# A change to a kernel

A Trainium2 kernel in raw Bass. Each change is traced through the code before it is run; then its result is given, and at the end why.

## The inputs

From the reference program:

~~~python
kernel_name = 'mk_flamingo_gated_d1_seqx_r8_a9c8e6'
~~~

The reference program's inputs, by name, type and shape:

~~~text
x: float32 [16, 128, 256]
ctx_2048: float32 [16, 128, 256]
g_xattn: float32 [1]
g_ffn: float32 [1]
L0_xattn_Wq: float32 [256, 256]
L0_xattn_Wk: float32 [256, 256]
L0_xattn_Wv: float32 [256, 256]
L0_ffn_wq_gate: int32 [704, 256]
L0_ffn_s_gate: float32 [704]
L0_ffn_wq_up: int32 [704, 256]
L0_ffn_s_up: float32 [704]
L0_ffn_wq_down: int32 [256, 704]
L0_ffn_s_down: float32 [256]
~~~

## The kernel

This version passes the check below. Parts that the changes do not touch are left out, as marked.

~~~python
from contextlib import ExitStack
import concourse.bass as bass
from concourse import mybir
ALU = mybir.AluOpType
ACT = mybir.ActivationFunctionType
AX = mybir.AxisListType
F32 = mybir.dt.float32
F32R = mybir.dt.float32r
F16 = mybir.dt.float16
I32 = mybir.dt.int32
P = 128
HD = 8
# ... lines 13 to 22 left out
BLOCK = 32
SLOTW = HD + 1
HEADS_PER_OCTET = 8
def build_program(nc, x, ctx, g_xattn, g_ffn, Wq, Wk, Wv, wq_gate, s_gate, wq_up, s_up, wq_down, s_down, out):
    B, S, D = x.shape
    HID = wq_gate.shape[0]
    H = D // HD
    KC = D // P
    NJ = -(-HID // P)
    LAST = HID - (NJ - 1) * P
# ... lines 33 to 35 left out
    TOK = 2 * S
    assert S == P and D == 2 * P and H == 32 and B % 2 == 0 and NJ == 6
    def rows(j):
        return P if j < NJ - 1 else LAST
# ... lines 40 to 43 left out
    RUNS = tuple((w0 * HD, w1 * HD, count * HD, step * HD)
# ... lines 45 to 47 left out
    PREP = {"ffn2": 0, "ffn3": 1, "ffn4": 2, "ffn5": 3, "turn2": 4, "y0": 5, "y1": 6, "ffn0": 7, "ffn1": 8}
    NBANK = 3
# ... lines 50 to 60 left out
    def use(p, task):
        pos = TASKS.index(task)
        q = p if isinstance(p, int) else FIRST_STEADY
        n = sum(exists(i, t) for i in range(FIRST, q + 1) for k, t in enumerate(TASKS)
# ... lines 65 to 69 left out
    with ExitStack() as stack:
        def sb(name, shape, dt=F32):
            return stack.enter_context(nc.sbuf_tensor(name, shape, dt))
        def sem(name):
            return stack.enter_context(nc.semaphore(name))
        x_all = sb("x_all", [P, B, D])
        ctx_sb = sb("ctx_sb", [P, 2, D])
        w_raw = sb("w_raw", [P, 3, KC, D])
        w_hi = sb("w_hi", [P, KC, 3 * D], F32R)
        w_lo = sb("w_lo", [P, KC, 3 * D], F32R)
        gu_int = sb("gu_int", [P, 2, NJ, D], I32)
        dn_int = sb("dn_int", [P, KC, HID], I32)
        gu_raw = sb("gu_raw", [P, 2, NJ, D])
        dn_raw = sb("dn_raw", [P, KC, HID])
        gu_hi = sb("gu_hi", [P, NJ, 2, KC, P], F32R)
        gu_lo = sb("gu_lo", [P, NJ, 2, KC, P], F32R)
        dn_hi = sb("dn_hi", [P, NJ, D], F32R)
        dn_lo = sb("dn_lo", [P, NJ, D], F32R)
# ... lines 88 to 92 left out
        scales = sb("scales", [P, 3, NJ])
        half_gate = sb("half_gate", [P, NJ])
        down_scale = sb("down_scale", [P, D])
# ... lines 96 to 105 left out
        xn = sb("xn", [P, 2, D])
        x1n = sb("x1n", [P, 2, D])
        x_root = [sb(f"x_root_{part}", [P, B]) for part in ("in", "y", "xy", "v", "p")]
        root = [sb(f"root_{part}", [P, 2 * H + 1]) for part in ("in", "y", "xy", "v", "p")]
# ... lines 110 to 112 left out
        squares = sb("squares", [P, 2 * D])
# ... lines 114 to 123 left out
        attn = sb("attn", [P, D])
        x2_hi = sb("x2_hi", [P, KC, TOK], F32R)
        x2_lo = sb("x2_lo", [P, KC, TOK], F32R)
        tanh_g = sb("tanh_g", [P, 2, TOK])
        silu2 = sb("silu2", [P, 2, TOK])
        hidden = sb("hidden", [P, 3, TOK])
        h_hi = sb("h_hi", [P, NJ, TOK], F32R)
        h_lo = sb("h_lo", [P, NJ, TOK], F32R)
        y_sb = sb("y_sb", [P, 2, D])
        score_ps = [stack.enter_context(nc.psum_tensor(f"score_ps{i}", [P, HEADS_PER_OCTET, P], F32)) for i in range(2)]
        pv_ps = stack.enter_context(nc.psum_tensor("pv_ps", [P, 512], F32))
        bank = [stack.enter_context(nc.psum_tensor(f"bank{i}", [P, 512], F32)) for i in range(NBANK)]
# ... lines 136 to 157 left out
        drained = [sem(f"drained{i}") for i in range(NBANK)]
# ... lines 159 to 173 left out
        squares_ready = sem("squares_ready")
        sums_ready = sem("sums_ready")
        unit_ready = sem("unit_ready")
        qk_hi_ready = sem("qk_hi_ready")
        qk_lo_ready = sem("qk_lo_ready")
        qk_parts_ready = sem("qk_parts_ready")
        scores_ready = sem("scores_ready")
        probs_ready = sem("probs_ready")
        pv_done = sem("pv_done")
        o_turned_ready = sem("o_turned_ready")
        inv_den_ready = sem("inv_den_ready")
        x1_ready = sem("x1_ready")
        x2_hi_ready = sem("x2_hi_ready")
        tanh_g_ready = sem("tanh_g_ready")
        silu2_ready = sem("silu2_ready")
        h_hi_ready = sem("h_hi_ready")
        h_lo_ready = sem("h_lo_ready")
        y_scaled = sem("y_scaled")
        last_y_scaled = sem("last_y_scaled")
        result_ready = sem("result_ready")
        def tile_of(b):
            if isinstance(b, int):
                return x_all[:, b, :]
            return x_all[:, bass.ds(b, 1), :].rearrange("p a d -> p (a d)")
        def dram_tile(t, b):
            if isinstance(b, int):
                return t[b]
            return t[bass.ds(b, 1)].rearrange("a s d -> (a s) d")
        def w_transposed(m):
            return score_ps[m % 2][:, 0:4, :] if m < 2 else score_ps[0][:, 4:8, :]
        def head_view(n, part):
            per, first, count = ((3, 0, 8), (2, 24, 4))[part]
            return bass.AP(v_blocks, (n * H + first) * BLOCK,
                           [[2 * H * BLOCK, P], [per * BLOCK, count], [BLOCK + SLOTW, per], [1, HD]])
        def w_run(w, m, run_of):
            _, at, count, _ = RUNS[run_of]
            return bass.AP(w, m * D + at, [[KC * 3 * D, P], [3 * D, KC], [4 * HD, 4], [1, count]])
        def w_psum_run(m, run_of):
# ... lines 212 to 217 stand in the diff
            with eng.Fori(FIRST_STEADY, LAST_STEADY + 1) as p:
                iteration(p)
            for p in range(LAST_STEADY + 1, PAIRS + 2):
                iteration(p)
        def here(p, task):
            return exists(p, task) if isinstance(p, int) else True
        def has_tile(p, b):
            return 0 <= b < B if isinstance(p, int) else True
        def ending(p):
            return isinstance(p, int) and p >= PAIRS - 1
        def has_roots(p, b):
            return -2 <= b <= B if isinstance(p, int) else True
        block = stack.enter_context(nc.Block())
        @block.sync
        def _(sp):
            sp.dma_start(x_all[:, 0, :], x[0]).then_inc(x_loaded[0], 16)
            sp.dma_start(w_raw[:, 0, :, :], Wq.rearrange("(c p) d -> p c d", p=P)).then_inc(w_loaded[0], 16)
            sp.dma_start(ctx_sb[:, 0, :], ctx[0]).then_inc(ctx_loaded[0], 16)
            for c, w in enumerate((Wk, Wv)):
                both = w.rearrange("(p two) d -> p two d", two=2)
                sp.dma_start(w_raw[:, 1:3, c, :], both).then_inc(w_loaded[1], 16)
            sp.dma_start(x_all[:, 1:4, :], x[1:4].rearrange("b p d -> p b d")).then_inc(x_loaded[1], 16)
            sp.dma_start(ctx_sb[:, 1, :], ctx[1]).then_inc(ctx_loaded[1], 16)
            sp.dma_start(gates[:, 0:1], g_xattn.rearrange("(a d) -> a d", a=1).to_broadcast([P, 1])).then_inc(small_loaded, 16)
            sp.dma_start(gates[:, 1:2], g_ffn.rearrange("(a d) -> a d", a=1).to_broadcast([P, 1])).then_inc(small_loaded, 16)
            sp.dma_start(down_scale[:], s_down.rearrange("(a d) -> a d", a=1).to_broadcast([P, D])).then_inc(small_loaded, 16)
            full = (NJ - 1) * P
            for k, s in enumerate((s_gate, s_up)):
                with nc.allow_non_contiguous_dma(reason="704 scales, one to a partition"):
                    sp.dma_start(scales[:, k, 0:NJ - 1], s[0:full].rearrange("(j p) -> p j", p=P)).then_inc(small_loaded, 16)
                sp.dma_start(scales[0:LAST, k, NJ - 1:NJ], s[full:HID].rearrange("(p j) -> p j", j=1)).then_inc(small_loaded, 16)
            for k, w in enumerate((wq_gate, wq_up)):
                sp.dma_start(gu_int[:, k, 0:NJ - 1, :], w[0:full, :].rearrange("(j p) d -> p j d", p=P)).then_inc(ffn_w_loaded, 16)
                sp.dma_start(gu_int[0:LAST, k, NJ - 1, :], w[full:HID, :]).then_inc(ffn_w_loaded, 16)
            sp.dma_start(dn_int[:], wq_down.rearrange("(c p) h -> p c h", p=P)).then_inc(ffn_w_loaded, 16)
            sp.dma_start(x_all[:, 4:B, :], x[4:B].rearrange("b p d -> p b d")).then_inc(x_loaded[2], 16)
            def iteration(p):
                for e in range(2):
# ... lines 256 to 258 left out
                        sp.dma_start(ctx_sb[:, e, :], dram_tile(ctx, b + 4)).then_inc(ctx_loaded[e], 16)
                    if isinstance(p, int) and p == 0 and e == 1:
                        sp.wait_ge(w_max_steps, 6)
                        sp.dma_start(weight_max_row[:], weight_max[:, 5:6]).then_inc(w_max_row_loaded, 16)
                    if e == 1 and (not isinstance(p, int) or p >= 2):
                        for k in range(2):
                            done = 2 * (p - 2) + k
                            sp.wait_ge(result_ready, done + 3)
                            sp.dma_start(dram_tile(out, done), tile_of(done)).then_inc(stored, 16)
            run(sp, iteration)
            sp.wait_ge(stored, 16 * B)
        @block.gpsimd
        def _(pool):
            nc.gpsimd.memset(ident[:], 0.0).then_inc(ident_zeroed, 1)
            pool.wait_ge(ident_zeroed, 1)
            nc.gpsimd.affine_select(out=ident[:], in_=ident[:], compare_op=ALU.not_equal, fill=1.0, base=0,
                                    pattern=[[-1, P]], channel_multiplier=1).then_inc(ident_ready, 1)
            pool.wait_ge(ident_ready, 1)
            nc.gpsimd.tensor_copy(ident16[:], ident[:]).then_inc(ident16_ready, 1)
            nc.gpsimd.memset(v_blocks[:], 0.0).then_inc(v_zeroed, 1)
            pool.wait_ge(v_zeroed, 1)
            for e in range(2):
                v = v_blocks[:, e, 0:24 * BLOCK].rearrange("p (t c) -> p t c", c=3 * BLOCK)
                for i in range(3):
                    nc.gpsimd.memset(v[:, :, i * (BLOCK + SLOTW) + HD:i * (BLOCK + SLOTW) + HD + 1], 1.0)
                w = v_blocks[:, e, 24 * BLOCK:].rearrange("p (t c) -> p t c", c=2 * BLOCK)
                for i in range(2):
                    nc.gpsimd.memset(w[:, :, i * (BLOCK + SLOTW) + HD:i * (BLOCK + SLOTW) + HD + 1], 1.0)
                last = nc.gpsimd.memset(w[:, :, 3 * SLOTW - 1:3 * SLOTW], 1.0)
            last.then_inc(v_ready_ones, 1)
            nc.gpsimd.memset(y_sb[:, 0, :], 0.0).then_inc(result_ready, 1)
            nc.gpsimd.memset(y_sb[:, 1, :], 0.0).then_inc(result_ready, 1)
            def split_qk(p, e):
                b = 2 * p + e
                if not has_tile(p, b + 2):
                    return
                pool.wait_ge(qk_hi_ready, b + 3)
                nc.gpsimd.tensor_tensor(qk_parts[:, :, 1, :], qk_unit[:], qk_parts[:, :, 0, :],
                                        ALU.subtract).then_inc(qk_lo_ready, 1)
# ... lines 298 to 306 stand in the diff
                    k, n = use(p, f"out{e}")
                    pool.wait_ge(drained[k], n)
                    nc.gpsimd.tensor_tensor(tile_of(b), tile_of(b), attn[:], ALU.add).then_inc(x1_ready, 1)
            def add_y(p, e):
                if isinstance(p, int) and p == PAIRS + 1:
                    return
                done = 2 * (p - 2) + e
                k, n = use(p, f"y{e}")
                pool.wait_ge(drained[k], n)
                nc.gpsimd.tensor_tensor(y_sb[:, e, :], y_sb[:, e, :], down_scale[:], ALU.mult).then_inc(y_scaled, 1)
                pool.wait_ge(y_scaled, done + 1)
                nc.gpsimd.tensor_tensor(tile_of(done), tile_of(done), y_sb[:, e, :], ALU.add).then_inc(result_ready, 1)
            def qk_norm(p, e):
                b = 2 * p + e
                if not has_tile(p, b + 2):
                    return
                pool.wait_ge(root_steps, (ROOT_STEPS + 1) * (b + 3))
                k, m = use(p, f"qk{e}")
                pool.wait_ge(drained[k], m)
                if since(b, -1):
                    pool.wait_ge(qk_lo_ready, b + 2)
                nc.gpsimd.tensor_tensor(qk_unit[:], qk_raw[:], root_y[:, 0:2 * H].unsqueeze(2).to_broadcast([P, 2 * H, HD]),
                                        ALU.mult).then_inc(unit_ready, 1)
            def real(p, task):
                return here(p, task) and not (isinstance(p, int) and p == 0)
            def split_chunks(p, q, chunks):
                if real(p, f"ffn{chunks[0]}"):
                    for j in chunks:
                        split_hidden(p, q, j)
            def iteration(p):
                add_attention(p, 0)
                split_chunks(p - 1, 1, (0, 1))
                qk_norm(p, 0)
                split_chunks(p, 2, (2,))
                split_qk(p, 0)
                split_chunks(p, 2, (3, 4, 5))
                add_attention(p, 1)
                qk_norm(p, 1)
                split_qk(p, 1)
# ... lines 346 to 350 left out
        def _(act):
            def upper_weight(m):
                act.wait_ge(w_turned, m + 1)
                if m == 2:
                    nc.scalar.copy(w_hi[:, :, m * D:(m + 1) * D], w_transposed(m).rearrange("p (k a) n -> p k (a n)", k=KC)
                                   ).then_inc(w_hi_ready, 1)
                    return
                for run_of in range(len(RUNS)):
                    last = nc.scalar.copy(w_run(w_hi, m, run_of), w_psum_run(m, run_of))
                last.then_inc(w_hi_ready, 1)
            def convert_gate_up():
                act.wait_ge(minus_ready, 1)
                act.wait_ge(ffn_w_loaded, 16 * 5)
                for k in range(2):
                    nc.scalar.activation(gu_raw[:, k, 0:NJ - 1, :], gu_int[:, k, 0:NJ - 1, :], ACT.Identity,
                                         bias=minus_zero_point[:])
                    nc.scalar.activation(gu_raw[0:LAST, k, NJ - 1, :], gu_int[0:LAST, k, NJ - 1, :], ACT.Identity,
                                         bias=minus_zero_point[0:LAST, :])
# ... lines 369 to 380 left out
            def drain_pv(p, e):
                b = 2 * p + e
                if has_tile(p, b - 1):
                    act.wait_ge(pv_done, OCTETS * b)
                    nc.scalar.copy(o_turned[:, 1 - e, :], pv_ps[:, 0:3 * P]).then_inc(o_turned_ready, 1)
            def drain_v(p, e):
# ... lines 387 to 395 left out
                src = bank[k][:, 0:24 * HD].rearrange("p (t i d) -> p t i d", i=3, d=HD)
                nc.scalar.activation(head_view(n, 0), src, ACT.Identity, scale=tanh_gates[:, 0:1])
                src = bank[k][:, 24 * HD:D].rearrange("p (t i d) -> p t i d", i=2, d=HD)
                nc.scalar.activation(head_view(n, 1), src, ACT.Identity, scale=tanh_gates[:, 0:1]).then_inc(drained[k], 1)
            def turn_hi(p, e):
                b = 2 * p + e
                if has_tile(p, b + 2):
                    k, m = use(p, f"turn{e}")
                    act.wait_ge(filled[k], m)
                    nc.scalar.copy(xc_hi[:, e, :, :].rearrange("p a n -> p (a n)"), bank[k][:]).then_inc(xc_hi_ready, 1)
            def stack_keys(p, e):
                b = 2 * p + e
                if has_tile(p, b + 1):
                    k, m = use(p, f"stackk{e}")
                    act.wait_ge(filled[k], m)
                    nc.scalar.copy(k_stack[:, 1 - e, :, :].rearrange("p g n -> p (g n)"),
                                   bank[k][:].bitcast(F16)).then_inc(drained[k], 1)
            def square(p, e):
                b = 2 * p + e
                if has_tile(p, b + 2):
# ... lines 416 to 419 left out
                    nc.scalar.activation(squares[:], bank[k][:], ACT.Square).then_inc(squares_ready, 1)
            def copy_qk(p, e):
                b = 2 * p + e
                if has_tile(p, b + 2):
# ... lines 424 to 427 left out
                    nc.scalar.copy(qk_raw[:].rearrange("p h d -> p (h d)"), bank[k][:]).then_inc(drained[k], 1)
            def normalize(p, e):
# ... lines 430 to 432 left out
                if isinstance(b, int):
                    batch = 1 + [b < last for first, last in BATCHES].index(True)
                    act.wait_ge(x_bias_ready, batch)
                    one = slice(b, b + 1)
# ... lines 437 to 447 left out
                act.wait_ge(x1_bias_ready, b + 1)
                if since(b, 2):
                    k, m = use(p if e else p - 1, "turn2")
                    act.wait_ge(filled[k], m)
                nc.scalar.activation(x1n[:, 1 - e, :], tile_of(b), ACT.Identity, bias=x1_bias[:], scale=root_y[:, 2 * H:]).then_inc(x1n_ready, 1)
            def drain_y(p, e):
                task = f"y{e}"
                if not here(p, task):
                    return
                k, m = use(p, task)
                if isinstance(p, int) and p == 0:
                    prep(task, k, m)
                    return
                if isinstance(p, int) and p == PAIRS + 1:
                    return
                done = 2 * (p - 2) + e
                act.wait_ge(filled[k], m)
                act.wait_ge(result_ready, done + 1)
                nc.scalar.copy(y_sb[:, e, :], bank[k][:, 0:D]).then_inc(drained[k], 1)
            def tanh_chunk(p, q, j):
                task = f"ffn{j}"
                if not here(p, task):
                    return
                k, m = use(p, task)
                if isinstance(p, int) and p == 0:
                    prep(task, k, m)
                    return
                n = NJ * (p - q) + j
                act.wait_ge(filled[k], m)
                if isinstance(n, int) and n == 0:
                    act.wait_ge(scale_steps, 2)
                if since(n, 2):
                    act.wait_ge(silu2_ready, n - 1)
                r = rows(j)
                nc.scalar.activation(tanh_g[0:r, j % 2, :], bank[k][0:r, 0:TOK], ACT.Tanh,
                                     scale=half_gate[0:r, j:j + 1]).then_inc(tanh_g_ready, 1)
            def upper(p, q, j):
                task = f"ffn{j}"
# ... lines 486 to 505 stand in the diff
                    return
                k, m = use(p, "turn2")
                if isinstance(p, int) and p == 0:
                    prep("turn2", k, m)
                    return
                act.wait_ge(filled[k], m)
                nc.scalar.copy(x2_hi[:].rearrange("p c n -> p (c n)"), bank[k][:]).then_inc(x2_hi_ready, 1)
            def begin(p):
                first = isinstance(p, int) and p == FIRST
                drain_pv(p, 0)
                exp_octet(p, 0, 0)
                turn_hi(p, 0)
                if first:
                    upper_weight(2)
                    act.wait_ge(small_loaded, 16 * 7)
                    nc.scalar.activation(tanh_gates[:], gates[:], ACT.Tanh).then_inc(tanh_ready, 1)
                exp_octet(p, 0, 1)
                drain_v(p, 0)
                if not first:
                    normalize(p, 0)
                upper(p - 1, 1, 0)
                if isinstance(p, int) and p == PAIRS + 1:
                    tanh_chunk(p, 2, 2)
                upper(p - 1, 1, 1)
                stack_keys(p, 0)
            def iteration(p):
                first = isinstance(p, int) and p == FIRST
                square(p, 0)
                exp_octet(p, 0, 2)
                copy_qk(p, 0)
                if first:
                    normalize(p, 0)
                if not (isinstance(p, int) and p == PAIRS + 1):
                    tanh_chunk(p, 2, 2)
                tanh_chunk(p, 2, 3)
                exp_octet(p, 0, 3)
                upper(p, 2, 2)
                if isinstance(p, int) and p == PAIRS - 1:
# ... lines 544 to 590 left out
        def _(dve):
# ... lines 592 to 594 left out
            def root_chain(buffers, cols, count, before, first=1, last=ROOT_STEPS):
                r_in, y, xy, v, q = (b[:, cols] for b in buffers)
                stt = nc.vector.scalar_tensor_tensor
                steps = (
                    lambda: stt(out=xy, in0=r_in, scalar=-1.0, in1=y, op0=ALU.mult, op1=ALU.mult),
                    lambda: stt(out=v, in0=xy, scalar=1.0, in1=y, op0=ALU.mult, op1=ALU.mult),
                    lambda: stt(out=y, in0=v, scalar=3 * START_SCALE ** 2, in1=y, op0=ALU.add, op1=ALU.mult),
                    lambda: stt(out=xy, in0=r_in, scalar=1.0, in1=y, op0=ALU.mult, op1=ALU.mult),
                    lambda: stt(out=v, in0=xy, scalar=1.0, in1=y, op0=ALU.mult, op1=ALU.mult),
                    lambda: stt(out=q, in0=v, scalar=-10 / 3 * MID_SCALE ** 2, in1=v, op0=ALU.add, op1=ALU.mult),
                    lambda: stt(out=y, in0=q, scalar=5 * MID_SCALE ** 4, in1=y, op0=ALU.add, op1=ALU.mult),
# ... lines 606 to 613 left out
            def x_means(i):
# ... lines 615 to 622 left out
                nc.vector.tensor_scalar(x_root[1][:, first:last].bitcast(I32), x_root[0][:, first:last].bitcast(I32), -0.5,
                                        START_BITS, ALU.mult, ALU.add).then_inc(x_root_steps, 1)
            def x_roots(i, first=1, last=ROOT_STEPS):
                root_chain(x_root, slice(*BATCHES[i]), x_root_steps, (ROOT_STEPS + 1) * i, first, last)
            def x_offsets(i):
                first, last = BATCHES[i]
                dve.wait_ge(x_root_steps, (ROOT_STEPS + 1) * (i + 1))
                nc.vector.scalar_tensor_tensor(out=x_bias[:, first:last], in0=x_mean_var[:, first:last, 0], scalar=-1.0,
                                               in1=x_root[1][:, first:last], op0=ALU.mult, op1=ALU.mult).then_inc(x_bias_ready, 1)
            def lower_weight(m):
                dve.wait_ge(w_hi_ready, m + 1)
                if m == 2:
                    nc.vector.tensor_tensor(w_lo[:, :, m * D:(m + 1) * D], w_transposed(m).rearrange("p (k a) n -> p k (a n)", k=KC),
                                            w_hi[:, :, m * D:(m + 1) * D].bitcast(F32), ALU.subtract).then_inc(w_lo_ready, 1)
                    return
                for run_of in range(len(RUNS)):
                    last = nc.vector.tensor_tensor(w_run(w_lo, m, run_of), w_psum_run(m, run_of),
                                                   w_run(w_hi, m, run_of).bitcast(F32), ALU.subtract)
# ... lines 641 to 654 left out
            def root_inputs(p, e):
# ... lines 656 to 664 left out
                if has_tile(p, b + 2):
                    dve.wait_ge(sums_ready, b + 3)
                    nc.vector.tensor_scalar(root_in[:, 0:2 * H], sums[:], HD * RMS_EPS, UNIT ** -2, ALU.add, ALU.mult).then_inc(eps_added, 1)
# ... lines 668 to 671 left out
                nc.vector.tensor_scalar(root_y[:].bitcast(I32), root_in[:].bitcast(I32), -0.5, START_BITS, ALU.mult,
                                        ALU.add).then_inc(root_steps, 1)
            def x1_offset(p, e):
                b = 2 * p + e
                if has_tile(p, b - 1):
                    dve.wait_ge(root_steps, (ROOT_STEPS + 1) * (b + 3))
                    nc.vector.scalar_tensor_tensor(out=x1_bias[:], in0=x1_mean_var[:, 0:1], scalar=-1.0, in1=root_y[:, 2 * H:],
                                                   op0=ALU.mult, op1=ALU.mult).then_inc(x1_bias_ready, 1)
            def roots(p, e, first, last):
                b = 2 * p + e
                if has_roots(p, b):
                    root_chain(root, slice(0, 2 * H + 1), root_steps, (ROOT_STEPS + 1) * (b + 2), first, last)
            def turn_lo(p, e):
                b = 2 * p + e
                if has_tile(p, b + 2):
# ... lines 687 to 689 left out
                    nc.vector.tensor_tensor(xc_lo[:, e, :, :].rearrange("p a n -> p (a n)"), bank[k][:],
                                            xc_hi[:, e, :, :].rearrange("p a n -> p (a n)").bitcast(F32),
                                            ALU.subtract).then_inc(drained[k], 1)
# ... lines 693 to 718 left out
            def stack_queries(p, e):
                b = 2 * p + e
                if has_tile(p, b + 1):
                    k, m = use(p, f"stackq{e}")
                    dve.wait_ge(filled[k], m)
                    nc.vector.tensor_copy(q_stack[:, 1 - e, :, :].rearrange("p g n -> p (g n)"),
                                          bank[k][:].bitcast(F16)).then_inc(drained[k], 1)
            def out_reciprocal(p, e):
                b = 2 * p + e - 1
                if has_tile(p, b):
                    k, m = use(p, f"out{e}")
                    dve.wait_ge(filled[k], m)
                    nc.vector.reciprocal(inv_den[:], out_slots(k)[:, :, :, HD]).then_inc(inv_den_ready, 1)
            def out_slots(k):
                blocks = bank[k][:, 0:3 * P].rearrange("p (t c) -> p t c", c=BLOCK)
                return blocks[:, :, 0:3 * SLOTW].rearrange("p t (i c) -> p t i c", c=SLOTW)
            def out_divide(p, e):
                b = 2 * p + e - 1
                if not has_tile(p, b):
                    return
                k, m = use(p, f"out{e}")
                dve.wait_ge(inv_den_ready, b + 1)
                if since(b, 1):
                    dve.wait_ge(x1_ready, b)
                for t0, t1, per, h0 in ((0, 8, 3, 0), (8, 12, 2, 24)):
                    dst = attn[:, h0 * HD:(h0 + (t1 - t0) * per) * HD].rearrange("p (t i d) -> p t i d", i=per, d=HD)
                    last = nc.vector.tensor_tensor(dst, out_slots(k)[:, t0:t1, 0:per, 0:HD],
                                                   inv_den[:, t0:t1, 0:per].unsqueeze(3).to_broadcast([P, t1 - t0, per, HD]),
                                                   ALU.mult)
                last.then_inc(drained[k], 1)
            def statistics2(p, e):
                b = 2 * p + e - 1
                if has_tile(p, b):
                    dve.wait_ge(x1_ready, b + 1)
                    nc.vector.bn_stats(x1_stats[:], tile_of(b)).then_inc(stats2_ready, 1)
            def gate(p, q, j):
                task = f"ffn{j}"
                if not here(p, task):
                    return
                k, m = use(p, task)
                if isinstance(p, int) and p == 0:
                    prep(task, k, m)
                    return
                n = NJ * (p - q) + j
                r = rows(j)
# ... lines 764 to 770 stand in the diff
                if not here(p, task) or isinstance(p, int) and p == 0:
# ... lines 772 to 797 stand in the diff
                    return
                k, m = use(p, "turn2")
                if isinstance(p, int) and p == 0:
                    prep("turn2", k, m)
                    return
                dve.wait_ge(filled[k], m)
                dve.wait_ge(x2_hi_ready, p)
                nc.vector.tensor_tensor(x2_lo[:].rearrange("p c n -> p (c n)"), bank[k][:],
                                        x2_hi[:].rearrange("p c n -> p (c n)").bitcast(F32),
                                        ALU.subtract).then_inc(drained[k], 1)
            def prep_y(p, e):
                if isinstance(p, int) and p == 0:
                    prep(f"y{e}", *use(p, f"y{e}"))
            def add_last_pair():
                for e in range(2):
                    k, n = use(PAIRS + 1, f"y{e}")
                    dve.wait_ge(filled[k], n)
                    nc.vector.tensor_tensor(y_sb[:, e, :], bank[k][:, 0:D], down_scale[:], ALU.mult).then_inc(last_y_scaled, 1)
                for e in range(2):
                    done = B - 2 + e
                    dve.wait_ge(last_y_scaled, e + 1)
                    nc.vector.tensor_tensor(tile_of(done), tile_of(done), y_sb[:, e, :], ALU.add).then_inc(result_ready, 1)
            def scale_setup():
                dve.wait_ge(small_loaded, 16 * 7)
                for r, j0, j1 in ((P, 0, NJ - 1), (LAST, NJ - 1, NJ)):
# ... lines 823 to 829 stand in the diff
            def widest_weight(part):
                dve.wait_ge(w_converted, 1)
                if part < 2:
                    nc.vector.tensor_reduce(weight_max[:, part:part + 1], gu_raw[:, part, 0:NJ - 1, :], AX.XY, ALU.max,
                                            apply_absolute_value=True).then_inc(w_max_steps, 1)
                    nc.vector.tensor_reduce(weight_max[0:LAST, 3 + part:4 + part], gu_raw[0:LAST, part, NJ - 1, :], AX.X, ALU.max,
                                            apply_absolute_value=True).then_inc(w_max_steps, 1)
                    return
                nc.vector.tensor_reduce(weight_max[:, 2:3], dn_raw[:], AX.XY, ALU.max, apply_absolute_value=True).then_inc(w_max_steps, 1)
                dve.wait_ge(w_max_steps, 5)
                nc.vector.tensor_reduce(weight_max[:, 5:6], weight_max[:, 0:5], AX.X, ALU.max).then_inc(w_max_steps, 1)
            def any_wide_weight():
                dve.wait_ge(w_max_row_loaded, 16)
                nc.vector.tensor_reduce(wide_max[:], weight_max_row[:], AX.X, ALU.max).then_inc(w_max_steps, 1)
                dve.wait_ge(w_max_steps, 7)
                nc.vector.tensor_scalar(wide[:], wide_max[:], F32R_INTEGERS, None, ALU.is_gt).then_inc(w_max_steps, 1)
            def begin(p):
                first = isinstance(p, int) and p == FIRST
                second = isinstance(p, int) and p == FIRST + 1
                out_reciprocal(p, 0)
                turn_lo(p, 0)
                if first:
                    lower_weight(2)
                    x_statistics(1, 1, 4)
                    x_means(1)
                    x_roots(1)
                    x_offsets(1)
                out_divide(p, 0)
                if second:
                    x_statistics(2, 10, B)
                stack_queries(p, 0)
                if second:
                    x_means(2)
                    widest_weight(0)
                if isinstance(p, int) and p == PAIRS:
                    gate(p, 2, 2)
                statistics2(p, 0)
            def iteration(p):
                first = isinstance(p, int) and p == FIRST
# ... lines 869 to 952 left out
        def _(pe):
# ... lines 954 to 960 left out
            def claim(p, task):
                k, m = use(p, task)
                if since(m, 2):
                    pe.wait_ge(drained[k], m - 1)
                return k
            def scores(p, e, t):
# ... lines 967 to 970 left out
                if t == 0:
                    k, m = use(p, "stackq0") if e else use(p - 1, "stackq1")
                    pe.wait_ge(drained[k], m)
                    k, m = use(p, "stackk0") if e else use(p - 1, "stackk1")
                    pe.wait_ge(drained[k], m)
# ... lines 976 to 979 left out
                for s in (0, 4, 1, 5, 2, 6, 3, 7):
                    tile, g = 2 * (t % 2) + s // 4, 4 * (t // 2) + s % 4
                    of = slice(BLOCK * tile, BLOCK * (tile + 1))
                    last = nc.tensor.matmul(score_ps[t % 2][:, s, :], k_stack[of, e, g, :], q_stack[of, e, g, :],
# ... lines 984 to 1005 left out
            def v_ready_of(p, b, e):
                if e == 0:
                    k, m = use(p - 1, "v1")
                    return drained[k], m
                k, m = use(p, "v0")
                return drained[k], m
            def turn(p, e):
# ... lines 1013 to 1017 left out
                for c in range(KC):
                    last = nc.tensor.transpose(bank[k][:, (KC + c) * P:(KC + c + 1) * P], ctx_sb[:, e, c * P:(c + 1) * P], ident[:])
                last.then_inc(ctx_turned, 1)
                pe.wait_ge(xn_ready, b + 3)
                for c in range(KC):
                    last = nc.tensor.transpose(bank[k][:, c * P:(c + 1) * P], xn[:, e, c * P:(c + 1) * P], ident[:])
                last.then_inc(filled[k], 1)
            def project(dst, tile, source, column):
                n = 0
                for c in range(KC):
                    for a, w in ((xc_hi, w_hi), (xc_hi, w_lo), (xc_lo, w_hi)):
                        n += 1
                        last = nc.tensor.matmul(dst, a[:, tile, KC * source + c, :], w[:, c, column * D:(column + 1) * D],
                                                start=(n == 1), stop=(n == 3 * KC))
                return last
            def queries_keys(p, e):
# ... lines 1034 to 1038 left out
                pe.wait_ge(drained[j], m)
                if isinstance(b, int) and b == -2:
                    pe.wait_ge(w_lo_ready, 2)
                project(bank[k][:, 0:D], e, 0, 0)
                project(bank[k][:, D:2 * D], e, 1, 1).then_inc(filled[k], 1)
            def values(p, e):
# ... lines 1045 to 1050 left out
                project(bank[k][:, 0:D], 1 - e, 1, 2).then_inc(filled[k], 1)
            def stacks(p, e):
# ... lines 1053 to 1057 left out
                for name in ("stackq", "stackk"):
# ... lines 1059 to 1061 left out
                    dst = bank[k][:].bitcast(F16)
# ... lines 1063 to 1067 left out
            def out_rows(p, e):
# ... lines 1069 to 1072 left out
                pe.wait_ge(o_turned_ready, b)
                for r in range(3):
                    last = nc.tensor.transpose(bank[k][:, r * P:(r + 1) * P], o_turned[:, 1 - e, r * P:(r + 1) * P], ident[:])
                last.then_inc(filled[k], 1)
            def prep(task):
                part = PREP[task]
                k = claim(0, task)
                pe.wait_ge(w_converted, 1)
                if part < NJ:
                    r = rows(part)
                    for a in range(2):
                        for c in range(KC):
                            col = (KC * a + c) * P
                            last = nc.tensor.transpose(bank[k][:, col:col + r], gu_raw[0:r, a, part, c * P:(c + 1) * P], ident[0:r, 0:r])
                else:
                    for a in range(2):
                        j = 2 * (part - NJ) + a
                        for c in range(KC):
                            col = a * D + c * P
                            last = nc.tensor.transpose(bank[k][0:rows(j), col:col + P], dn_raw[:, c, j * P:j * P + rows(j)], ident[:])
                last.then_inc(filled[k], 1)
            def turn2(p):
                if not here(p, "turn2"):
                    return
                if isinstance(p, int) and p == 0:
                    return prep("turn2")
                k = claim(p, "turn2")
                pe.wait_ge(x1n_ready, 2 * p)
                for c in range(KC):
                    for e in range(2):
                        last = nc.tensor.transpose(bank[k][:, c * TOK + e * P:c * TOK + (e + 1) * P], x1n[:, e, c * P:(c + 1) * P], ident[:])
                last.then_inc(filled[k], 1)
            def chunk(p, j, wide_weights):
                task = f"ffn{j}"
                if not here(p, task):
                    return
                if isinstance(p, int) and p == 0:
                    return prep(task)
                k = claim(p, task)
# ... lines 1112 to 1129 stand in the diff
                    return
# ... lines 1131 to 1145 stand in the diff
                for chunks in (range(NJ - 2), (NJ - 2,), (NJ - 1,)):
                    for e in range(2):
                        if 0 in chunks:
                            claim(p, f"y{e}")
                        k, _ = use(p, f"y{e}")
# ... lines 1151 to 1160 stand in the diff
            def iteration(p, wide_weights=False):
                weigh(p, 0, 0)
                scores(p, 0, 0)
                turn(p, 0)
                scores(p, 0, 1)
                out_rows(p, 0)
                weigh(p, 0, 1)
                values(p, 0)
                stacks(p, 0)
                queries_keys(p, 0)
                scores(p, 0, 2)
                weigh(p, 0, 2)
                chunk(p, 2, wide_weights)
                chunk(p, 3, wide_weights)
                scores(p, 0, 3)
                weigh(p, 0, 3)
                chunk(p, 4, wide_weights)
                weigh(p, 1, 0)
                scores(p, 1, 0)
                chunk(p, 5, wide_weights)
                turn(p, 1)
                scores(p, 1, 1)
                out_rows(p, 1)
                weigh(p, 1, 1)
                values(p, 1)
                if isinstance(p, int) and p == FIRST:
                    queries_keys(p, 1)
                    stacks(p, 1)
                else:
                    stacks(p, 1)
                    queries_keys(p, 1)
                turn2(p)
                scores(p, 1, 2)
                weigh(p, 1, 2)
                if isinstance(p, int) and p == PAIRS + 1:
                    return down_last(wide_weights)
                down(p, 0, wide_weights)
                scores(p, 1, 3)
                weigh(p, 1, 3)
                down(p, 1, wide_weights)
                chunk(p, 0, wide_weights)
                chunk(p, 1, wide_weights)
# ... lines 1203 to 1228 left out
~~~

## The check

Each version is built for the chip and then run in the instruction-level simulator with its race detector on. The run must end, and the outputs must be finite and agree with the reference within bounds. A version can fail by a data race, a semaphore race, a deadlock, NaN or inf, wrong values, a read of memory that it has not written, or a refusal by the build. The simulator fills memory that was never written with NaN and refuses most reads of bytes that still belong to an earlier tile.

## Change 1, to the kernel above

~~~diff
--- before.py
+++ after.py
@@ -212,6 +212,14 @@
             at, _, count, step = RUNS[run_of]
             half = 0 if m < 2 else 4 * P
             return bass.AP(score_ps[m % 2], half + at, [[HEADS_PER_OCTET * P, P], [D, KC], [step, 4], [1, count]])
+        def hidden_rows(j):
+            return slice(0, P) if j < NJ - 1 else slice(LAST, 2 * LAST)
+        def gate_up_columns(w, j):
+            if j < NJ - 1:
+                return w[:, j, :, :, :]
+            return w[:, j, 0, :, :].rearrange("p c (a n) -> p a c n", a=2)
+        def down_rows(j):
+            return (0,) if j < NJ - 1 else (0, LAST)
         def run(eng, iteration, first=FIRST):
             for p in range(first, FIRST_STEADY):
                 iteration(p)
@@ -298,9 +306,14 @@
             def split_hidden(p, q, j):
                 n = NJ * (p - q) + j
                 pool.wait_ge(h_hi_ready, n + 1)
-                r = rows(j)
-                nc.gpsimd.tensor_tensor(h_lo[0:r, j, :], hidden[0:r, j % 3, :], h_hi[0:r, j, :].bitcast(F32),
+                of = hidden_rows(j)
+                lower = h_lo[:, j, :] if j < NJ - 1 else h_hi[0:LAST, j, :]
+                if j == NJ - 1:
+                    pool.wait_ge(h_lo_ready, n)
+                nc.gpsimd.tensor_tensor(lower, hidden[of, j % 3, :], h_hi[of, j, :].bitcast(F32),
                                         ALU.subtract).then_inc(h_lo_ready, 1)
+                if j == NJ - 1:
+                    pool.wait_ge(h_lo_ready, n + 1)
             def add_attention(p, e):
                 b = 2 * p + e - 1
                 if has_tile(p, b):
@@ -486,20 +499,21 @@
                 if not here(p, task) or isinstance(p, int) and p == 0:
                     return
                 k, m = use(p, task)
-                r = rows(j)
                 act.wait_ge(drained[k], m)
-                nc.scalar.copy(h_hi[0:r, j, :], hidden[0:r, j % 3, :]).then_inc(h_hi_ready, 1)
+                of = hidden_rows(j)
+                nc.scalar.copy(h_hi[of, j, :], hidden[of, j % 3, :]).then_inc(h_hi_ready, 1)
             def prep(task, k, m):
                 part = PREP[task]
                 act.wait_ge(filled[k], m)
                 if part < NJ:
-                    nc.scalar.copy(gu_hi[:, part, :, :, 0:rows(part)],
+                    nc.scalar.copy(gate_up_columns(gu_hi, part),
                                    bank[k][:].rearrange("p (a c n) -> p a c n", a=2, c=KC)[:, :, :, 0:rows(part)]
                                    ).then_inc(prep_hi, 1)
                     return
                 for a in range(2):
                     j = 2 * (part - NJ) + a
-                    last = nc.scalar.copy(dn_hi[0:rows(j), j, :], bank[k][0:rows(j), a * D:(a + 1) * D])
+                    for at in down_rows(j):
+                        last = nc.scalar.copy(dn_hi[at:at + rows(j), j, :], bank[k][0:rows(j), a * D:(a + 1) * D])
                 last.then_inc(prep_hi, 1)
             def turn2_hi(p):
                 if not here(p, "turn2"):
@@ -764,7 +778,7 @@
                 if isinstance(n, int) and n == 0:
                     dve.wait_ge(scale_steps, 5)
                 dve.wait_ge(tanh_g_ready, n + 1)
-                nc.vector.scalar_tensor_tensor(out=silu2[0:r, j % 2, :], in0=tanh_g[0:r, j % 2, :], scalar=1.0,
+                nc.vector.scalar_tensor_tensor(out=silu2[hidden_rows(j), j % 2, :], in0=tanh_g[0:r, j % 2, :], scalar=1.0,
                                                in1=bank[k][0:r, 0:TOK], op0=ALU.add, op1=ALU.mult).then_inc(silu2_ready, 1)
             def up(p, q, j):
                 task = f"ffn{j}"
@@ -772,26 +786,28 @@
                     return
                 k, m = use(p, task)
                 n = NJ * (p - q) + j
-                r = rows(j)
                 dve.wait_ge(silu2_ready, n + 1)
                 if since(n, 3):
                     dve.wait_ge(h_lo_ready, n - 1 if j == 2 and not isinstance(p, int) else n - 2)
-                nc.vector.scalar_tensor_tensor(out=hidden[0:r, j % 3, :], in0=silu2[0:r, j % 2, :], scalar=scales[0:r, 2, j:j + 1],
-                                               in1=bank[k][0:r, TOK:2 * TOK], op0=ALU.mult, op1=ALU.mult).then_inc(drained[k], 1)
+                of = hidden_rows(j)
+                half = slice(TOK, 2 * TOK) if j < NJ - 1 else slice(0, TOK)
+                nc.vector.scalar_tensor_tensor(out=hidden[of, j % 3, :], in0=silu2[of, j % 2, :], scalar=scales[of, 2, j:j + 1],
+                                               in1=bank[k][of, half], op0=ALU.mult, op1=ALU.mult).then_inc(drained[k], 1)
             def prep(task, k, m):
                 part = PREP[task]
                 dve.wait_ge(filled[k], m)
                 dve.wait_ge(prep_hi, part + 1)
                 if part < NJ:
                     r = rows(part)
-                    nc.vector.tensor_tensor(gu_lo[:, part, :, :, 0:r],
+                    nc.vector.tensor_tensor(gate_up_columns(gu_lo, part),
                                             bank[k][:].rearrange("p (a c n) -> p a c n", a=2, c=KC)[:, :, :, 0:r],
-                                            gu_hi[:, part, :, :, 0:r].bitcast(F32), ALU.subtract).then_inc(drained[k], 1)
+                                            gate_up_columns(gu_hi, part).bitcast(F32), ALU.subtract).then_inc(drained[k], 1)
                     return
                 for a in range(2):
                     j = 2 * (part - NJ) + a
-                    last = nc.vector.tensor_tensor(dn_lo[0:rows(j), j, :], bank[k][0:rows(j), a * D:(a + 1) * D],
-                                                   dn_hi[0:rows(j), j, :].bitcast(F32), ALU.subtract)
+                    for at in down_rows(j):
+                        last = nc.vector.tensor_tensor(dn_lo[at:at + rows(j), j, :], bank[k][0:rows(j), a * D:(a + 1) * D],
+                                                       dn_hi[0:rows(j), j, :].bitcast(F32), ALU.subtract)
                 last.then_inc(drained[k], 1)
             def turn2_lo(p):
                 if not here(p, "turn2"):
@@ -823,7 +839,7 @@
                     nc.vector.tensor_scalar(half_gate[0:r, j0:j1], scales[0:r, 0, j0:j1], 0.5, None, ALU.mult).then_inc(scale_steps, 1)
                 dve.wait_ge(scale_steps, 2)
                 for r, j0, j1 in ((P, 0, NJ - 1), (LAST, NJ - 1, NJ)):
-                    nc.vector.tensor_tensor(scales[0:r, 2, j0:j1], half_gate[0:r, j0:j1], scales[0:r, 1, j0:j1],
+                    nc.vector.tensor_tensor(scales[hidden_rows(j0), 2, j0:j1], half_gate[0:r, j0:j1], scales[0:r, 1, j0:j1],
                                             ALU.mult).then_inc(scale_steps, 1)
                 dve.wait_ge(tanh_ready, 1)
                 nc.vector.tensor_scalar(down_scale[:], down_scale[:], tanh_gates[:, 1:2], None, ALU.mult).then_inc(scale_steps, 1)
@@ -1112,18 +1128,21 @@
                 if j == 0:
                     i, m = use(p, "turn2")
                     pe.wait_ge(drained[i], m)
-                r = rows(j)
-                for a in range(2):
+                for a in range(2 if j < NJ - 1 else 1):
                     n = 0
                     for c in range(KC):
                         for w, xx in products(wide_weights, gu_hi, gu_lo, x2_hi, x2_lo):
                             n += 1
-                            last = nc.tensor.matmul(bank[k][0:r, a * TOK:(a + 1) * TOK], w[:, j, a, c, 0:r], xx[:, c, :],
+                            last = nc.tensor.matmul(bank[k][:, a * TOK:(a + 1) * TOK], w[:, j, a, c, :], xx[:, c, :],
                                                     start=(n == 1), stop=(n == (4 if wide_weights else 2) * KC))
                 last.then_inc(filled[k], 1)
             def products(wide_weights, w_upper, w_lower, upper, lower):
                 pairs = [(w_upper, upper), (w_upper, lower)]
                 return pairs + [(w_lower, upper), (w_lower, lower)] if wide_weights else pairs
+            def down_products(wide_weights, j):
+                if j < NJ - 1:
+                    return products(wide_weights, dn_hi, dn_lo, h_hi, h_lo)
+                return [(dn_hi, h_hi), (dn_lo, h_hi)] if wide_weights else [(dn_hi, h_hi)]
             def down(p, e, wide_weights):
                 task = f"y{e}"
                 if not here(p, task):
@@ -1131,15 +1150,13 @@
                 if isinstance(p, int) and p == 0:
                     return prep(task)
                 k = claim(p, task)
-                n = 0
                 for j in range(NJ):
                     if e == 0:
                         pe.wait_ge(h_lo_ready, NJ * (p - 2) + j + 1)
-                    r = rows(j)
-                    for w, hh in products(wide_weights, dn_hi, dn_lo, h_hi, h_lo):
-                        n += 1
-                        last = nc.tensor.matmul(bank[k][:, 0:D], hh[0:r, j, e * P:(e + 1) * P], w[0:r, j, :],
-                                                start=(n == 1), stop=(n == (4 if wide_weights else 2) * NJ))
+                    pairs = down_products(wide_weights, j)
+                    for n, (w, hh) in enumerate(pairs):
+                        last = nc.tensor.matmul(bank[k][:, 0:D], hh[:, j, e * P:(e + 1) * P], w[:, j, :],
+                                                start=(j == 0 and n == 0), stop=(j == NJ - 1 and n == len(pairs) - 1))
                 last.then_inc(filled[k], 1)
             def down_last(wide_weights):
                 p = PAIRS + 1
@@ -1151,10 +1168,9 @@
                         for j in chunks:
                             if e == 0:
                                 pe.wait_ge(h_lo_ready, NJ * (p - 2) + j + 1)
-                            r = rows(j)
-                            pairs = products(wide_weights, dn_hi, dn_lo, h_hi, h_lo)
+                            pairs = down_products(wide_weights, j)
                             for n, (w, hh) in enumerate(pairs):
-                                last = nc.tensor.matmul(bank[k][:, 0:D], hh[0:r, j, e * P:(e + 1) * P], w[0:r, j, :],
+                                last = nc.tensor.matmul(bank[k][:, 0:D], hh[:, j, e * P:(e + 1) * P], w[:, j, :],
                                                         start=(j == 0 and n == 0), stop=(j == NJ - 1 and n == len(pairs) - 1))
                         if j == NJ - 1:
                             last.then_inc(filled[k], 1)
~~~

### Trace

1. The hunks in order.
 - New helpers: `hidden_rows(j)`, `gate_up_columns(w, j)` and `down_rows(j)`, for chunk j = 5.
 - `split_hidden` (Pool): the destination for j = 5 becomes `h_hi[0:LAST, 5, :]`, the sources move to `hidden_rows`, and two waits on `h_lo_ready` are added.
 - `upper` (ScalarE): `h_hi` and `hidden` are indexed by `hidden_rows`. `prep` (ScalarE): `gu_hi` uses the packed view, and `dn_hi` is written at one or two row offsets.
 - `gate` and `up` (VectorE): `silu2`, `hidden`, `scales` and the bank halves change. `prep` (VectorE): `gu_lo` and `dn_lo` change in the same way.
 - `scale_setup`: the destination rows of `scales[..., 2, ...]` change.
 - `chunk`: one accumulation group for j = 5, full 128 columns. `down`, `down_last`: full 128 rows, one or two products for j = 5.

2. Sizes. The inputs line "L0_ffn_wq_gate: int32 [704, 256]" gives HID = 704. NJ = 6 is asserted, so LAST = 704 - 640 = 64. `hidden_rows(5)` is rows 64 to 127, and `hidden_rows(0..4)` is rows 0 to 127. D = 256, S = 128, TOK = 256, KC = 2. 2 * LAST = 128 = P, so two halves of 64 fill a chunk exactly.

3. Packed gate/up weights. `w[:, j, 0, :, :].rearrange("p c (a n) -> p a c n", a=2)` has shape [128, 2, 2, 64] with element steps 64, 128, 1. The source is the bank viewed as [128, 2, 2, 128], cut to `0:rows(part)` = 64, which matches. PE `prep` wrote exactly columns `col:col + r` with r = 64 and col = 0, 128, 256, 384, so each read column is written. For c = 0 and 1 the stationary operand `w[:, 5, 0, c, :]` holds gate columns 0 to 63 and up columns 64 to 127. Does any element of `gu_hi[:, 5, 0]` stay unwritten? Two a, two c and 64 n make 256 elements, the whole slice. `gu_hi[:, 5, 1]` is no longer written, and `range(2 if j < NJ - 1 else 1)` no longer reads it. `gu_lo` has the same view.

4. `chunk` for j = 5. The output is `bank[k][:, 0:256]`: 128 partitions, one bank, with `start` on n = 1 and `stop` on the last. Gate lands in rows 0 to 63 and up in rows 64 to 127. For j < 5, rows(j) was already 128, so the operands are the same as before. `last` is bound on every path before `last.then_inc(filled[k], 1)`.

5. `tanh_chunk`, `gate`, `up` at j = 5. ScalarE writes `tanh_g[0:64, 1, :]` from bank rows 0 to 63. VectorE writes `silu2[64:128, 1, :]` from `tanh_g[0:64]` and bank rows 0 to 63: 64 channels, output start 64, one SBUF tensor and one PSUM tensor. The Trainium skill's VectorE page makes the hang depend on two SBUF tensor inputs in different quadrants; there is one here. `up` reads `silu2[64:128, 1]`, `scales[64:128, 2, 5:6]` and `bank[k][64:128, 0:256]`, and writes `hidden[64:128, 2]`. All partitions line up, and the value is silu times up.
 Could ScalarE's tanh collide with `up` in the bank? `gate` waits `tanh_g_ready` n + 1 and `up` waits `silu2_ready` n + 1, so the three are in series.

6. Who writes `scales[64:128, 2, 5]`? `scale_setup` with j0 = 5 writes `scales[hidden_rows(5), 2, 5:6]` from `half_gate[0:64]` and `scales[0:64, 1]`, both starting at partition 0. The DMAs fill k = 0 and 1 in those rows. The increments still number 2 + 2 + 1, so `dve.wait_ge(scale_steps, 5)` in `gate` at n = 0 covers the write before the first `up`.

7. `upper` and `split_hidden`. ScalarE writes `h_hi[64:128, 5]` from `hidden[64:128, 2]` after `drained[k]`. Pool waits `h_hi_ready` n + 1, then writes `h_hi[0:64, 5] = hidden[64:128, 2] - h_hi[64:128, 5]`. Reads and writes are in disjoint partitions. Both inputs start at 64, the output at 0, all in SBUF, with the same F32R output type that `h_lo` had.
 Is a shifted output legal on Pool? The skill's GPSIMD page says each core works on its native 16 partitions for `tensor_tensor`, and states no rule on an output that starts elsewhere. It does warn that consecutive Pool instructions do not order the cores and asks for a semaphore wait. The new waits supply that on both sides. Legality itself stays a residual doubt.

8. The new waits. For the first pair, Pool runs j = 0, 1 in the q = 1 call and then j = 2, 3, 4, 5. At j = 5, n = 5 and five splits precede, so `wait_ge(h_lo_ready, 5)` can be met; the split makes it 6, so `wait_ge(h_lo_ready, 6)` is met. A later pair with p - q = 3: n = 23, 23 splits precede, then 24. The printed increments of `h_lo_ready` are all Pool's, so the counts are unambiguous. The awaited work is already issued, so no cycle arises. Pool's special calls in the omitted lines 346 to 350 cannot be read.

9. Does Pool's write of `h_hi[0:64, 5]` overtake the previous pair's `down`? PE order is `down(p, 0)`, `down(p, 1)`, `chunk(p, 0)`, `chunk(p, 1)`, then chunks 2 to 5 of the next trip. Matmuls start and complete in program order by the skill's TensorE page, so `filled` of chunk 5 follows both `down` calls. Pool's write comes after `filled`, `drained` and `h_hi_ready` of that chunk. Ordered.
 In the other direction, `down` waits `h_lo_ready` at `NJ * (p - 2) + 6`, which includes Pool's write and, through `h_hi_ready`, ScalarE's.

10. Reuse of `hidden[:, 2]`. The next pair's j = 2 has n = 8, and `up` waits `h_lo_ready` for n - 2 = 6 in an unrolled trip, or n - 1 = 7 in the loop. Six already covers split 5. `silu2[:, 1]` is rewritten by `gate` on the same engine that read it in `up`, and the `up` in between waits `silu2_ready` for a `gate` issued after that read, which proves the read complete. The next tanh into slot 1 keeps its `silu2_ready` wait.

11. Down weights. Part 8 has j = 4, 5. `down_rows(5)` = (0, 64), so `dn_hi[0:64, 5]` and `dn_hi[64:128, 5]` both come from bank rows 0 to 63, which PE `prep` wrote. VectorE writes `dn_lo` for the same offsets after `prep_hi` part + 1. At offset 64 the inputs are PSUM at partition 0 and SBUF at 0; the skill's comparison is among SBUF inputs, and there is only one. Increments stay on the last instruction of each engine, so the counts are unchanged.

12. Arithmetic of `down`. For j = 5 the contraction over 128 rows is the lower half times `dn_hi` plus the upper half times `dn_hi`, the former two products. Wide weights add `dn_lo` with both. `start` falls once at j = 0, n = 0, and `stop` at j = 5, last pair. `h_lo[:, 5]` is never read now, so its unwritten bytes do no harm. `down_last` keeps its claims and waits, and its chunk split still has `(NJ - 1,)` last.

13. Names. `r` is still defined in `gate`, in VectorE `prep` and in `tanh_chunk`; where it was removed (`upper`, `up`, `split_hidden`, `chunk`, `down`, `down_last`) no printed line uses it.

14. Weighing. No fault was found in the printed lines. The riskiest new access is Pool's cross-partition write of `h_hi[0:64, 5, :]`. Its order against readers is closed by `pe.wait_ge(h_lo_ready, ...)` and by chunk 5's `filled` following the earlier `down`. What is left is whether that shifted Pool operand is accepted, and the omitted lines. The forecast is a pass.

Verdict before the run: it passes the check (chance of passing: 84 in 100).

### Result

The version passed the check. It also gave the right result on a Trainium2 chip.

## Why change 1 passed

A near version failed with a data race:

~~~text
RaceCondition: Serialization hazard (Pool instruction with Q7 core 4 reading SBUF partitions 64-79 then Pool instruction with Q7 core 0 reading SBUF partitions 64-79): the earlier instruction is Pool instruction #46 and engine Pool is only synchronized with Pool instructions through #43 when the current instruction issues; two Q7 cores both reading, or both writing, the same 16 SBUF partitions at the same time can corrupt data and hang the Pool engine (seen on trn2 hardware). Make the Pool engine wait for the earlier instruction's completion before it issues the current one.
Earlier instruction:
[cut]
~~~

From that version to this one:

~~~diff
--- before.py
+++ after.py
@@ -309,6 +309,10 @@
                 of = hidden_rows(j)
                 lower = h_lo[:, j, :] if j < NJ - 1 else h_hi[0:LAST, j, :]
+                if j == NJ - 1:
+                    pool.wait_ge(h_lo_ready, n)
                 nc.gpsimd.tensor_tensor(lower, hidden[of, j % 3, :], h_hi[of, j, :].bitcast(F32),
                                         ALU.subtract).then_inc(h_lo_ready, 1)
+                if j == NJ - 1:
+                    pool.wait_ge(h_lo_ready, n + 1)
             def add_attention(p, e):
                 b = 2 * p + e - 1
~~~

The riskiest place is the last chunk's split on Pool: `lower` is `h_hi[0:LAST, j, :]` while the sources are `hidden[of, j % 3, :]` and `h_hi[of, j, :]` on partitions 64 to 127. The Q7 cores are counted from an operand's start partition, so with start 64 core 0 reads partitions 64-79. An ordinary Pool instruction starting at 0 has core 4 on them. The near version lacks both waits, and its message names exactly this pair of cores: "Q7 core 4 reading SBUF partitions 64-79 then Pool instruction with Q7 core 0". Instruction #46 is the earlier one; likely it is the chunk 4 split, which Pool issues just before the shifted one, but the part of the message that would name it is cut.

`pool.wait_ge(h_lo_ready, n)` makes Pool wait for split n - 1, the Pool instruction issued just before in `split_chunks(p, 2, (3, 4, 5))`. `pool.wait_ge(h_lo_ready, n + 1)` makes the shifted split finish before the next full-width one, such as the add in `add_attention(p, 1)`. The rule is the message's: two cores must not read, or write, the same 16 partitions at once. The message shows only the order that the first wait closes, full-width then shifted; no version that lacks only the second wait was run.

The trace in hindsight. Steps 7 and 8 decided it: both waits were seen, judged satisfiable (5 then 6 for the first pair, 23 then 24 later), and tied to unordered Q7 cores. Step 7 gave only part of the cause. It cited the stale-read warning, and "each core works on its native 16 partitions" is false for this operand: with start 64, core 0 serves partitions 64-79. The hazard is two cores reading, or writing, the same 16 partitions, even without a data dependency. Step 14 put the risk in the write of `h_hi[0:64, 5, :]`; that output starts at 0 and keeps the usual cores, and the message reports the reads that start at 64.

The result settles step 7's doubt about the shifted output, on simulator and chip. Step 8 left lines 346 to 350 unread; the run shows no fault there.

To carry over. When a Pool compute instruction gets operands that start at another partition than its neighbours' do, count the Q7 cores from each start and check for a completion wait both before and after it, even where no data dependency exists.
